# A change to a kernel

A Trainium2 kernel in raw Bass. Each change is traced through the code before it is run; then its result is given, and at the end why.

## The inputs

From the reference program:

~~~python
kernel_name = 'mk_recurrent_d2_jaxref_r8_9d55b3'
~~~

The reference program's inputs, by name, type and shape:

~~~text
L0_attn_x: float32 [1, 2048, 128]
L0_attn_W: float32 [256, 128]
L0_ffn_conv_w: float32 [128, 128, 3]
L0_ffn_conv_b: float32 [128]
L0_ffn_wqkv: float32 [384, 128]
L0_ffn_bqkv: float32 [384]
L0_ffn_wo: float32 [128, 128]
L0_ffn_bo: float32 [128]
L0_ffn_ln1_g: float32 [128]
L0_ffn_ln1_b: float32 [128]
L0_ffn_gate_w: float32 [128, 8]
L0_ffn_gate_b: float32 [8]
L0_ffn_w1: float32 [8, 128, 512]
L0_ffn_b1: float32 [8, 512]
L0_ffn_w2: float32 [8, 512, 128]
L0_ffn_b2: float32 [8, 128]
L0_ffn_ln2_g: float32 [128]
L0_ffn_ln2_b: float32 [128]
L1_attn_w_norm: float32 [128]
L1_attn_W_in: float32 [512, 128]
L1_attn_W_dt: float32 [256, 256]
L1_attn_b_dt: float32 [256]
L1_attn_W_out: float32 [128, 256]
L1_ffn_Wr: float32 [128, 16]
L1_ffn_br: float32 [16]
L1_ffn_W1: float32 [16, 128, 512]
L1_ffn_W3: float32 [16, 128, 512]
L1_ffn_W2: float32 [16, 512, 128]
L1_ffn_gamma: float32 [16, 128]
L1_ffn_beta: float32 [16, 128]
~~~

## The kernel

This version passes the check below. Parts that the changes do not touch are left out, as marked.

~~~python
from contextlib import ExitStack
import concourse.bass as bass
from concourse import mybir
ALU = mybir.AluOpType
ACT = mybir.ActivationFunctionType
AX = mybir.AxisListType
F32 = mybir.dt.float32
BF16 = mybir.dt.bfloat16
U32 = mybir.dt.uint32
P = 128
N = 2048
T = N // P
CH = 512
C = N // CH
TC = CH // P
# ... lines 16 to 18 left out
PARTS = 3
# ... lines 20 to 25 left out
VW = 32
# ... lines 27 to 30 left out
SLOTS = 3
EARLY = 3
E0, F0 = 8, 512
E1, F1 = 16, 512
FT = F0 // P
NT = 16 * -(-((2 * N + (P - 1) * E1) // P) // 16)
# ... lines 37 to 64 left out
W_RING = 4
PICK = 32
class Chain:
    def __init__(self, eng, sem):
        self.eng, self.sem, self.base, self.n = eng, sem, 0, 0
# ... lines 70 to 72 left out
    def settle(self):
        self.eng.wait_ge(self.sem, self.base + self.n)
    def step(self, ins):
        self.did(ins)
        self.settle()
    def total(self):
# ... lines 79 to 83 left out
        self.at = {step: i + 1 for i, step in enumerate(steps)}
        self.total = len(steps)
    def n(self, step, c):
        return self.at[step, c]
class Steps:
    def __init__(self, **steps):
        self.banks, self.before, at = steps, {}, 0
# ... lines 91 to 93 left out
        self.total = at
    def n(self, step, c=None):
        return self.before[step] + (self.banks[step] if c is None else c + 1)
def bank_of(n):
    return (n - 1) % 8
def build(nc, x, mats, cols, rows, b2, gains, pick, tri, ones, w1, w2, w_in, w_out, out):
    with ExitStack() as ctx:
        def sb(name, shape, dt=F32):
            return ctx.enter_context(nc.sbuf_tensor(name, shape, dt))
        def sem(name):
            return ctx.enter_context(nc.semaphore(name))
# ... lines 105 to 109 left out
        big = sb("big", [P, 12 * N])
# ... lines 111 to 129 left out
        gains_sb = sb("gains_sb", [2 * E1, 3 * P])
        pick_sb = sb("pick_sb", [PARTS * PICK, E0 * P], BF16)
        w_bufs = sb("w_bufs", [P, QUADS, F0])
        w1_buf, w2_buf = w_bufs[:, 0:2, :], w_bufs[:, 2:4, :]
# ... lines 134 to 145 left out
        probs = [ctx_sb[:, :, :].rearrange("p t d -> p (t d)").rearrange("p (s q) -> p s q", s=TC),
                 xnT[:, 0:N].rearrange("p (s q) -> p s q", s=TC),
# ... lines 148 to 150 left out
        x1T = xnT[:, 0:N]
# ... lines 152 to 155 left out
        p_stack = xcT[0:PARTS * PICK, 0:N // 2].bitcast(BF16)
        h_relu = xcT[:, N // 2:N].rearrange("p (s q) -> p s q", s=2)
        h_wt = ctx_sb[:, :, :].rearrange("p t d -> p (t d)").rearrange("p (s q) -> p s q", s=4)
        pT = tmpT[0:E0, :]
        xn2 = xn
        xn2T = tmpT
        hN = ctx_sb
# ... lines 163 to 169 stand in the diff
        tri_bf = sb("tri_bf", [P, 2 * P], BF16)
        rms = sb("rms", [P, T])
        route = w1_buf[:, :, :].rearrange("p a f -> p (a f)")
        rp, place = (route[:, i * T * E1:(i + 1) * T * E1].rearrange("p (t e) -> p t e", t=T) for i in range(2))
        tot, upto = (route[:, i * T * E1:(i + 1) * T * E1].rearrange("p (e t) -> p e t", t=T) for i in range(2, 4))
# ... lines 175 to 183 left out
        of_tile = [a.bitcast(BF16).rearrange("p (t n) -> p t n", t=T) for a in (
# ... lines 185 to 187 left out
        wgt = sb("wgt", [P, 2, T])
        hot = w2_buf[:, 0, :].rearrange("p (k t e) -> p k t e", k=2, t=T)
        hot_w = late[:, N // 2:N // 2 + T * 2 * E1].rearrange("p (t e) -> p t e", t=T)
        hot_wT = ctx_sb[0:2 * E1, :, :].rearrange("p t d -> p (t d)")
        mask = sb("mask", [P, T, E1], BF16)
        reset = sb("reset", [P, E1, T])
        n_tiles = sb("n_tiles", [P, E1])
        end = sb("end", [P, E1])
        pos = sb("pos", [P, 2, T])
        pos_i = sb("pos_i", [P, 2, T], U32)
# ... lines 198 to 207 stand in the diff
        y_st = sb("y_st", [P, RING, 6])
        y_rstd = sb("y_rstd", [P, RING])
        spare = col_sb[:, COLS["spare"][0]:COLS["spare"][1]]
        xn_dram = nc.dram_tensor("xn_dram", [N, P], F32, kind="Internal").ap()
        yt_dram = nc.dram_tensor("yt_dram", [3 * N + NT * P, P], F32, kind="Internal").ap()
        PS = ctx.enter_context(nc.psum_tensor("PS", [P, 8, CH], F32))
        parts_dram = nc.dram_tensor("parts_dram", [2, PARTS, P, N], BF16, kind="Internal").ap()
# ... lines 215 to 217 left out
        def mat(name):
            return mat_sb[:, MATS[name][0]:MATS[name][1]]
        def col(name, i=0):
            return col_sb[:, COLS[name][0] + i:COLS[name][0] + i + 1]
        def row(name):
            return row_sb[:, ROWS[name][0]:ROWS[name][1]]
        ident = mat("ident")
# ... lines 225 to 288 left out
        p_mm = sem("p_mm")
        y_mm = sem("y_mm")
        r_dve = sem("r_dve")
        wall_in = sem("wall_in")
# ... lines 293 to 299 stand in the diff
        norm3 = sem("norm3")
        rms_sum = sem("rms_sum")
        rms_root = sem("rms_root")
        rms_inv = sem("rms_inv")
# ... lines 304 to 306 left out
        mask_set = sem("mask_set")
        pos_set = sem("pos_set")
        hot_w_set = sem("hot_w_set")
        te_set = sem("te_set")
# ... lines 311 to 318 stand in the diff
        xt_mm = sem("xt_mm")
        xt_act = sem("xt_act")
        g_mm = sem("g_mm")
        g_act = sem("g_act")
# ... lines 323 to 347 left out
        PROJ = Order(("T", 0), ("T", 1), ("X", 0), ("T", 2), ("X", 1), ("T", 3), ("X", 2), ("X", 3),
                     *(("K", c) for c in range(C)), *(("Q", c) for c in range(C)), *(("V", c) for c in range(C)),
                     *(("GD", i) for i in range(2 * C)))
        GD_BANKS = (7, 0, 1, 2)
        FIRST, OTHERS = slice(0, CH), slice(CH, N)
        POST_MM = Steps(O=C, Y=C, G=1, p=C, s=2)
        P_BANKS, S_BANKS = (1, 2, 3, 7), (6, 0)
        POST_ACT = Steps(Y=C, p=C, s=2)
        POST_DVE = Steps(O=C, G=1)
        HB, PB = 4, 6
        SUM_MM = Steps(R=C, S=C)
# ... lines 359 to 365 stand in the diff
        def key_tile(s, r):
            return r % 2 * (T // 2) + 2 * s + r // 2
        def load_queries(eng, h, landed):
            for g in range(2):
                for a, (at, times) in enumerate(((0, 3), (3, 3), (6, 1))):
                    rows_of = slice(g * GROUP + at * DH, g * GROUP + (at + times) * DH)
                    eng.dma_start(q_all[rows_of, h, FIRST],
                                  parts_dram[0, a, h * DH:(h + 1) * DH, FIRST].partition_broadcast(times))\
                        .then_inc(landed, 16)
        def load_keys(eng, h, g):
            keys = slice(g * KEYS, (g + 1) * KEYS)
            for at, upto in ((0, 3), (3, 3), (6, 1)):
                rows_of = slice(g * GROUP + at * DH, g * GROUP + (at + upto) * DH)
                eng.dma_start(k_all[rows_of, h, :], parts_dram[1, 0:upto, h * DH:(h + 1) * DH, keys])\
                    .then_inc(k_in[h % 4], 16)
        def load_chunk(eng, qc, p):
            a = (0, 0, 0, 1, 1, 1, 2)[p]
            at = slice(qc * CH, (qc + 1) * CH)
            for g in range(2):
                rows_of = slice(g * GROUP + p * DH, g * GROUP + (p + 1) * DH)
                eng.dma_start(q_all[rows_of, :, at], parts_dram[0, a, :, at].rearrange("(h d) n -> d h n", h=H))\
# ... lines 387 to 395 stand in the diff
            for c in range(C):
                sp.dma_start(x_sb[:, c * TC:(c + 1) * TC, :], xv[:, c * TC:(c + 1) * TC, :]).then_inc(x_in[c], 16)
            sp.wait_ge(mats_in, 16)
            sp.dma_start(mat_sb[:, MATS_1:MATS_W], mats[:, MATS_1:MATS_W]).then_inc(mats2_in, 16)
# ... lines 400 to 449 left out
            def spread_inverses(qc):
# ... lines 451 to 454 left out
                sp.dma_start(o_inv, inv_dram[qc].unsqueeze(0).broadcast_to([DH, H, CH])).then_inc(inv_back, 16)
# ... lines 456 to 469 left out
            for par in range(2):
                sp.dma_start(w1_buf[:, par, :], w1[par]).then_inc(w1_in[par], 16)
                sp.dma_start(w2_buf[:, par, :], w2[par]).then_inc(w2_in[par], 16)
            sp.wait_ge(post_mm, 1)
            for k in range(2):
                w = E1 * F1 // 2
                sp.dma_start(big[:, k * w:(k + 1) * w], w_out[:, k * w:(k + 1) * w]).then_inc(wall_in, 16)
            for e in range(2, E0, 2):
                for par in range(2):
                    sp.wait_ge(h_mm, C * FT * (e + par - 1))
                    sp.dma_start(w1_buf[:, par, :], w1[e + par]).then_inc(w1_in[par], 16)
                    sp.wait_ge(y_mm, C * FT * (e + par - 1))
                    sp.dma_start(w2_buf[:, par, :], w2[e + par]).then_inc(w2_in[par], 16)
# ... lines 483 to 486 left out
            sp.wait_ge(te_set, 1)
            for n in range(NT):
                if n >= W_RING:
                    sp.wait_ge(g_mm, n - W_RING + 1)
# ... lines 491 to 497 stand in the diff
                for k, y in enumerate((y1, y2)):
                    at = k * N + c * CH
                    sp.dma_start(y[:, c * TC:(c + 1) * TC, :],
                                 yt_dram[at:at + CH, :].rearrange("(t p) d -> p t d", p=P)).then_inc(rows_back[c], 16)
# ... lines 502 to 507 left out
        def _(pool):
# ... lines 509 to 511 left out
            nc.gpsimd.memset(xnT[:, N + 1:N + 2], 0.0).then_inc(edges_set, 1)
# ... lines 513 to 522 left out
            def mix_gates(c):
                at = slice(c * CH, (c + 1) * CH)
                pool.wait_ge(gates_set, 2 * (c + 1))
                ch.step(nc.gpsimd.tensor_tensor(sT[:, at], sT[:, at], sig_h[:, at], ALU.add))
                nc.gpsimd.tensor_tensor(sT[:, at], sT[:, at], gate_z[:, at], ALU.mult).then_inc(gru_mix, 1)
            def split_maxima(b):
                pool.wait_ge(mx_used, 2 * TC * (b + 1))
                m = neg_m[:, b % 2, :]
                for u in range(TC):
                    ch.did(nc.gpsimd.tensor_scalar(m[:, u:u + 1], mx[:, b % 2, 2 * u:2 * u + 1],
                                                   mx[:, b % 2, 2 * u + 1:2 * u + 2], -1.0, ALU.max, ALU.mult))
# ... lines 534 to 540 left out
                nc.gpsimd.tensor_tensor(m_cols[:, 2 * TC:3 * TC], m_rest[:, :], zeros[:, :], ALU.add).then_inc(mp_ready, 1)
            def sum_quads(qc):
                at = slice(qc * CH, (qc + 1) * CH)
                pool.wait_ge(den_back, 16 * (qc + 1))
                for j in range(1, QUADS - 1):
                    ch.step(nc.gpsimd.tensor_tensor(den[:, 0, :], den[:, 0, :], den[:, j, :], ALU.add))
                nc.gpsimd.tensor_tensor(den[:, 0, :], den[:, 0, :], den[:, QUADS - 1, :], ALU.add).then_inc(den_sum, 1)
                pool.wait_ge(o_back, 16 * (qc + 1))
                ch.step(nc.gpsimd.tensor_tensor(ctxT[:, at], o_parts[:, 0, :], o_parts[:, 1, :], ALU.add))
                ch.step(nc.gpsimd.tensor_tensor(ctxT[:, at], ctxT[:, at], o_parts[:, 2, :], ALU.add))
                nc.gpsimd.tensor_tensor(ctxT[:, at], ctxT[:, at], o_parts[:, 3, :], ALU.add).then_inc(parts_sum, 1)
            def scale_sum(qc):
                at = slice(qc * CH, (qc + 1) * CH)
                pool.wait_ge(inv_back, 16 * (qc + 1))
                nc.gpsimd.tensor_tensor(ctxT[:, at], ctxT[:, at], o_inv, ALU.mult).then_inc(ctx_ready, 1)
# ... lines 556 to 576 left out
            sum_quads(C - 1)
            scale_sum(C - 1)
            pool.wait_ge(rms_inv, 1)
            pool.wait_ge(norm3, T)
# ... lines 581 to 596 stand in the diff
                pool.indirect_dma_start(xt[:, n % XT, :], None, xn_dram[:, :],
                                        bass.IndirectOffsetOnAxis(ap=token[:, n:n + 1], axis=0))\
                    .then_inc(xt_in[n % XT], 16)
            def scatter_outputs(i):
# ... lines 601 to 613 left out
        def _(act):
# ... lines 615 to 625 left out
            def copy_turned(c):
# ... lines 627 to 630 left out
                nc.scalar.copy(xnT[:, 1 + c * CH:1 + (c + 1) * CH], PS[:, bank_of(n), :]).then_inc(proj_act, 1)
# ... lines 632 to 664 left out
            for c in range(C):
# ... lines 666 to 669 left out
                nc.scalar.copy(V[:, c * TC:(c + 1) * TC, :, 0:DH],
                               PS[:, bank_of(n), :].rearrange("p (t h d) -> p t h d", t=TC, h=H)).then_inc(proj_act, 1)
            act.wait_ge(split_done, 3)
            for c in range(C):
# ... lines 674 to 676 left out
                bank = PS[:, GD_BANKS[2 * c % C], :]
                nc.scalar.activation(sig_h[:, at], bank, ACT.Relu, scale=-1.0).then_inc(relu_set, 1)
                nc.scalar.activation(sT[:, at], bank, ACT.Relu).then_inc(proj_act, 1)
                n = PROJ.n("GD", 2 * c + 1)
                act.wait_ge(proj_mm, n)
                bank = PS[:, GD_BANKS[(2 * c + 1) % C], :]
                nc.scalar.activation(gate_z[:, at], bank, ACT.Sigmoid).then_inc(gates_set, 1)
                nc.scalar.activation(gate_c[:, at], bank, ACT.Sigmoid, scale=-1.0).then_inc(proj_act, 1)
# ... lines 685 to 713 left out
            for c in range(C):
                if c + 1 < C:
                    root(1, c + 1)
                act.wait_ge(post_mm, POST_MM.n("Y", c))
# ... lines 718 to 728 left out
            def rectify(e, c, f):
# ... lines 730 to 733 left out
                act.nop().then_inc(bias_seen, 1)
# ... lines 735 to 760 left out
            for c in range(C):
                act.wait_ge(norm2, c + 1)
                nc.scalar.activation(x1[:, c * TC:(c + 1) * TC, :], x1[:, c * TC:(c + 1) * TC, :], ACT.Silu)\
                    .then_inc(silu0, 1)
            root(3, 0)
            for c in range(C):
# ... lines 767 to 771 left out
                act.wait_ge(second_mm, SECOND_MM.n("A", c))
                nc.scalar.copy(xn2T[:, c * CH:(c + 1) * CH], PS[:, bank_of(SECOND_MM.n("A", c)), :]).then_inc(second_act, 1)
            act.wait_ge(rms_inv, 1)
            act.wait_ge(norm3, T)
            for t in range(T // 2):
                nc.scalar.activation(hN[:, t, :], xn2[:, t, :], ACT.Copy, scale=rms[:, t:t + 1]).then_inc(h_norm, 1)
            act.wait_ge(route_exp, 1)
            nc.scalar.activation(rp[:, :, :], rp[:, :, :], ACT.Exp).then_inc(route_exp, 1)
            for c in range(C):
                act.wait_ge(second_mm, SECOND_MM.n("B", c))
                nc.scalar.activation(hT[:, c * CH:(c + 1) * CH], PS[:, bank_of(SECOND_MM.n("B", c)), :], ACT.Copy,
                                     scale=col("w_norm")).then_inc(second_act, 1)
            for j in range(2):
                for c in range(C):
                    n = SECOND_MM.n("UW"[j], c)
                    act.wait_ge(second_mm, n)
                    nc.scalar.activation(u[j][:, c * CH:(c + 1) * CH], PS[:, bank_of(n), :], ACT.Silu)\
                        .then_inc(second_act, 1)
            for j in range(2):
# ... lines 791 to 809 stand in the diff
                    act.wait_ge(g_mm, n - 3)
                nc.scalar.copy(xtT[:, n % 4, :], PS[:, XB, 0:P]).then_inc(xt_act, 1)
            def gate_slots(n):
                act.wait_ge(g_mm, n + 1)
                if n >= 4:
                    act.wait_ge(yt_mm, n - 3)
                nc.scalar.activation(hidT[:, n % 4, :], PS[:, H1B + n % 2, :], ACT.Silu).then_inc(g_act, 1)
            def roots(i):
# ... lines 818 to 824 stand in the diff
            for n in range(NT):
                if n + 1 < NT:
                    gate_slots(n + 1)
                if n + 3 < NT:
# ... lines 829 to 832 left out
            for c in range(C):
                act.wait_ge(hot_mm, c + 1)
                nc.scalar.copy(hot_wT[:, c * CH:(c + 1) * CH], PS[0:2 * E1, c, :]).then_inc(hot_act, 1)
# ... lines 836 to 840 left out
            for c in range(C):
                act.wait_ge(mixed, c + 1)
                nc.scalar.activation(y1[:, c * TC:(c + 1) * TC, :], y1[:, c * TC:(c + 1) * TC, :], ACT.Silu)\
                    .then_inc(silu1, 1)
        @block.vector
        def _(dve):
            ch = Chain(dve, dve_chain)
            v = nc.vector
            def norm_stats(tiles, c):
# ... lines 850 to 855 left out
                v.tensor_scalar(rstd[:, c * TC:(c + 1) * TC], moments[:, c * TC:(c + 1) * TC, 1], EPS, None,
                                ALU.add).then_inc(ln_var, 1)
            def norm_apply(out_buf, tiles, c, calls, tile_done):
                dve.wait_ge(ln_std, C * calls + c + 1)
                ch.step(v.reciprocal(rstd[:, c * TC:(c + 1) * TC], rstd[:, c * TC:(c + 1) * TC]))
                for i in range(TC):
                    t = c * TC + i
                    v.tensor_scalar(out_buf[:, t, :], tiles[:, i, :], moments[:, t, 0:1], rstd[:, t:t + 1],
                                    ALU.subtract, ALU.mult).then_inc(tile_done, 1)
            def chunk(buf, c):
                return buf[:, c * TC:(c + 1) * TC, :]
# ... lines 867 to 872 left out
            def take_rest(step, c):
# ... lines 874 to 877 left out
                v.scalar_tensor_tensor(full[:, at], PS[:, bank_of(n), :], col(bias), parts[:, 0, at],
                                       ALU.add, ALU.subtract).then_inc(rest_set, 1)
# ... lines 880 to 891 left out
            def maxima(g):
# ... lines 893 to 895 left out
                for half in range(2):
                    dve.wait_ge(mx_ready, 2 * g + half + 1)
                    v.tensor_reduce(mx[:, b % 2, 2 * u + half:2 * u + half + 1],
                                    PS[:, MB + 2 * half:MB + 2 * half + 2, :].rearrange("p b n -> p (b n)"),
                                    AX.X, ALU.max).then_inc(mx_used, 1)
# ... lines 901 to 917 left out
            dve.wait_ge(proj_act, PROJ.total)
            v.tensor_tensor_scan(sT[:, :], gate_c[:, :], sT[:, :], 0.0, ALU.mult, ALU.add).then_inc(gru_done, 1)
# ... lines 920 to 926 left out
            for c in range(C + 1):
# ... lines 928 to 930 left out
                if c > 0:
                    norm_apply(x1, projected(c - 1), c - 1, 1, ln1_done)
                    dve.wait_ge(ln1_done, c * TC)
                    dve.nop().then_inc(post_dve, 1)
            dve.wait_ge(post_mm, POST_MM.n("G"))
            v.tensor_tensor(gate_p[:, :, :], PS[:, bank_of(POST_MM.n("G")), 0:T * E0].rearrange("p (t e) -> p t e", e=E0),
                            row("gate_b").unsqueeze(1).broadcast_to([P, T, E0]), ALU.add).then_inc(post_dve, 1)
# ... lines 938 to 944 left out
            v.tensor_tensor(gate_p[:, :, :], gate_p[:, :, :], gate_s[:, :].unsqueeze(2).broadcast_to([P, T, E0]),
                            ALU.mult).then_inc(pp_ready, 1)
# ... lines 947 to 953 left out
            dve.nop().then_inc(pp_ready, 1)
# ... lines 955 to 977 left out
            def gain_shift(c):
                dve.wait_ge(norm2_tiles, (c + 1) * TC)
                ch.step(v.tensor_tensor(chunk(x1, c), chunk(x1, c), bc("ln2_g"), ALU.mult))
                v.tensor_tensor(chunk(x1, c), chunk(x1, c), bc("ln2_b"), ALU.add).then_inc(norm2, 1)
# ... lines 982 to 999 left out
            for c in range(C):
# ... lines 1001 to 1003 left out
                v.tensor_tensor(chunk(x1, c), chunk(x1, c),
                                PS[:, bank_of(n), :].rearrange("p (t d) -> p t d", t=TC),
                                ALU.mult).then_inc(sum_dve, 1)
                dve.wait_ge(sum_dve, c + 1)
                v.tensor_tensor(chunk(x_sb, c), chunk(x_sb, c), chunk(x1, c), ALU.add).then_inc(x_ready, 1)
# ... lines 1009 to 1015 left out
            v.tensor_scalar(rms[:, :], rms[:, :], EPS, None, ALU.add).then_inc(rms_sum, 1)
            dve.wait_ge(rms_root, 1)
            v.reciprocal(rms[:, :], rms[:, :]).then_inc(rms_inv, 1)
            def over_e(a):
                return a.unsqueeze(2).broadcast_to([P, T, E1])
            dve.wait_ge(second_mm, SECOND_MM.n("L"))
            v.tensor_tensor(rp[:, :, :], PS[:, bank_of(SECOND_MM.n("L")), 0:T * E1].rearrange("p (t e) -> p t e", e=E1),
                            row("br").unsqueeze(1).broadcast_to([P, T, E1]), ALU.add).then_inc(second_dve, 1)
            dve.wait_ge(second_dve, SECOND_DVE.n("L"))
            ch.step(v.tensor_reduce(rs[:, :], rp[:, :, :], AX.X, ALU.max))
            v.tensor_tensor(rp[:, :, :], rp[:, :, :], over_e(rs[:, :]), ALU.subtract).then_inc(route_exp, 1)
# ... lines 1027 to 1040 left out
            for k in range(2):
                ch.did(v.tensor_tensor(wgt[:, k, :], top[:, :, k], rs[:, :], ALU.mult))
                ch.did(v.tensor_tensor(hot[:, k, :, :], row("iota")[:, 0:E1].unsqueeze(1).broadcast_to([P, T, E1]),
                                       over_e(top_f[:, k, :]), ALU.is_equal))
            ch.settle()
            v.tensor_tensor(mask[:, :, :], hot[:, 0, :, :], hot[:, 1, :, :], ALU.add).then_inc(mask_set, 1)
            n = SECOND_MM.n("K")
            dve.wait_ge(second_mm, n)
            kb = PS[:, bank_of(n), :].rearrange("p (a t e) -> p a t e", a=2, t=T)
            ch.step(v.tensor_copy(tot[:, :, :], kb[:, 1, :, :].rearrange("p t e -> p e t")))
            ch.step(v.tensor_tensor_scan(upto[:, :, :].rearrange("p e t -> p (e t)"),
                                         reset[:, :, :].rearrange("p e t -> p (e t)"),
                                         tot[:, :, :].rearrange("p e t -> p (e t)"), 0.0, ALU.mult, ALU.add))
            ch.step(v.tensor_scalar(te_thr[:, :], row("iota")[:, 0:T], float(P), None, ALU.mult))
            ch.step(v.tensor_tensor(place[:, :, :].rearrange("p t e -> p (t e)").rearrange("p (e t) -> p e t", e=E1),
                                    upto[:, :, T - 1:T].broadcast_to([P, E1, T]),
                                    te_thr[:, :].unsqueeze(1).broadcast_to([P, E1, T]), ALU.is_gt))
            ch.step(v.tensor_reduce(n_tiles[:, :], place[:, :, :].rearrange("p t e -> p (t e)")
                                    .rearrange("p (e t) -> p e t", e=E1), AX.X, ALU.add))
            ch.step(v.tensor_tensor_scan(end[:, :], reset[:, 0, 1:2].broadcast_to([P, E1]), n_tiles[:, :], 0.0,
                                         ALU.mult, ALU.add))
            ch.step(v.tensor_tensor(upto[:, :, :], upto[:, :, :], tot[:, :, :], ALU.subtract))
            ch.step(v.tensor_tensor(n_tiles[:, :], end[:, :], n_tiles[:, :], ALU.subtract))
            ch.step(v.scalar_tensor_tensor(upto[:, :, :], n_tiles[:, :].unsqueeze(2).broadcast_to([P, E1, T]), float(P),
                                           upto[:, :, :], ALU.mult, ALU.add))
            v.tensor_tensor(place[:, :, :], upto[:, :, :].rearrange("p e t -> p t e"), kb[:, 0, :, :],
                            ALU.add).then_inc(second_dve, 1)
            dve.wait_ge(second_dve, SECOND_DVE.n("K"))
            for k in range(2):
                ch.step(v.tensor_tensor(rp[:, :, :], hot[:, k, :, :], place[:, :, :], ALU.mult))
                ch.step(v.tensor_reduce(pos[:, k, :], rp[:, :, :], AX.X, ALU.add))
            v.tensor_copy(pos_i[:, :, :], pos[:, :, :]).then_inc(pos_set, 1)
            dve.wait_ge(pos_set, 1)
            ch.did(v.tensor_scalar(near_i[:, :, :], pos_i[:, :, :], P - 1, None, ALU.bitwise_and))
            ch.did(v.tensor_scalar(far_i[:, :, :], pos_i[:, :, :], 7, None, ALU.logical_shift_right))
            ch.settle()
            ch.did(v.tensor_copy(far[:, :, :], far_i[:, :, :]))
            ch.did(v.tensor_copy(near[:, :, :], near_i[:, :, :]))
            ch.settle()
# ... lines 1080 to 1101 stand in the diff
                ch.step(v.scalar_tensor_tensor(u[j][:, :], lam[j][:, :], 1.0, u[j][:, :], ALU.subtract, ALU.mult))
                v.tensor_tensor_scan(lam[j][:, :], lam[j][:, :], u[j][:, :], 0.0, ALU.mult, ALU.subtract)\
                    .then_inc(lam_scan, 1)
            def place_tokens():
                n = SECOND_MM.n("R")
                dve.wait_ge(second_mm, n)
                v.tensor_copy(found[:, :], PS[:, bank_of(n), 0:2 * NT]).then_inc(second_dve, 1)
                dve.wait_ge(second_dve, SECOND_DVE.n("R"))
                ch.step(v.scalar_tensor_tensor(slot_f[:, :], found[:, 0:NT], float(P), found[:, NT:2 * NT],
                                               ALU.mult, ALU.add))
                ch.step(v.scalar_tensor_tensor(slot_f[:, :], slot_f[:, :], float(P), spare, ALU.subtract, ALU.subtract))
                ch.step(v.scalar_tensor_tensor(slot_f[:, :], found[:, 0:NT], 1.0, slot_f[:, :], ALU.min, ALU.mult))
                ch.step(v.tensor_tensor(slot_f[:, :], slot_f[:, :], spare, ALU.add))
# ... lines 1115 to 1134 stand in the diff
            def take_output(n):
                r = n % RING
                dve.wait_ge(yt_mm, n + 1)
                if n >= RING:
                    dve.wait_ge(y_out, 16 * (n - RING + 1))
                v.tensor_copy(y_ring[:, r, :], PS[:, YB + n % 2, 0:P]).then_inc(yt_dve, 1)
# ... lines 1141 to 1143 left out
                for group in GROUPS:
                    if n == group[-1]:
                        at = slice(group[0] % RING, r + 1)
                        v.tensor_scalar(y_rstd[:, at], y_mom[:, at, 1], EPS, None, ALU.add).then_inc(y_var, 1)
            def finish_outputs(i):
                dve.wait_ge(y_std, i + 1)
                at = slice(GROUPS[i][0] % RING, GROUPS[i][-1] % RING + 1)
                ch.step(v.reciprocal(y_rstd[:, at], y_rstd[:, at]))
                for n in GROUPS[i]:
                    r = n % RING
                    last = v.tensor_scalar(y_ring[:, r, :], y_ring[:, r, :], y_mom[:, r, 0:1], y_rstd[:, r:r + 1],
                                           ALU.subtract, ALU.mult)
                    if n < GROUPS[i][-1]:
                        ch.did(last)
                ch.settle()
                last.then_inc(y_norm, 1)
            dve.wait_ge(te_set, 1)
            multiply(0)
            for n in range(NT):
                if n + 1 < NT:
# ... lines 1164 to 1169 stand in the diff
            finish_outputs(len(GROUPS) - 4)
            take_output(NT - 1)
            for i in range(len(GROUPS) - 3, len(GROUPS)):
                finish_outputs(i)
            for c in range(C):
# ... lines 1175 to 1179 left out
                ch.did(v.tensor_tensor(chunk(y1, c), chunk(y1, c), g1, ALU.mult))
                ch.did(v.tensor_tensor(chunk(y2, c), chunk(y2, c), g2, ALU.mult))
                ch.settle()
                ch.step(v.tensor_tensor(chunk(y1, c), chunk(y1, c), chunk(y2, c), ALU.add))
                v.tensor_tensor(chunk(y1, c), chunk(y1, c), chunk_shift(c), ALU.add).then_inc(mixed, 1)
            for c in range(C):
                dve.wait_ge(silu1, c + 1)
                ch.step(v.tensor_tensor(chunk(y1, c), chunk(y1, c), chunk(s1, c), ALU.mult))
                v.tensor_tensor(chunk(x_sb, c), chunk(x_sb, c), chunk(y1, c), ALU.add).then_inc(done, 1)
        @block.tensor
        def _(pe):
            pe.wait_ge(ident_in, 16)
            def transposes(c):
                def mms(bank):
                    for i in range(TC):
                        pe.wait_ge(xn_ready, c * TC + i + 1)
                        last = pe.transpose(bank[:, i * P:(i + 1) * P], xn[:, c * TC + i, :], ident)
                    return last
                return mms
            def conv(c):
                def mms(bank):
                    pe.wait_ge(proj_act, PROJ.n("T", min(c + 1, C - 1)))
                    for k in range(3):
                        last = pe.matmul(bank, mat("conv")[:, k * P:(k + 1) * P], xnT[:, c * CH + k:c * CH + k + CH],
                                         start=(k == 0), stop=(k == 2))
                    return last
# ... lines 1206 to 1209 left out
            def values(c):
                def mms(bank):
                    pe.matmul(bank, ones_row[:, :], row("bv")[0:1, :], start=True, stop=False)
                    for i in range(TC):
                        t = c * TC + i
                        last = pe.matmul(bank[:, i * P:(i + 1) * P], xcT[:, t * P:(t + 1) * P],
                                         mat("qkv")[:, 2 * P:3 * P], start=False, stop=(i == TC - 1))
                    return last
                return mms
            def first(step, c, mms):
                mms(PS[:, bank_of(PROJ.n(step, c)), :]).then_inc(proj_mm, 1)
# ... lines 1221 to 1230 left out
            for c in range(C):
                pe.wait_ge(proj_act, PROJ.n("X", c))
# ... lines 1233 to 1241 left out
            def gates(i):
# ... lines 1243 to 1250 left out
                project(mat("gru")[:, at:at + P], xnT[:, 1:N + 1])(i // 2)(PS[:, GD_BANKS[i % C], :]).then_inc(proj_mm, 1)
            def maxima_half(g, half):
# ... lines 1253 to 1265 left out
                for k in range(2):
                    rows_of = slice(k * GROUP, k * GROUP + MROW)
                    mm = pe.matmul(PS[:, MB + 2 * half + k, :], q_all[rows_of, h, t * P:(t + 1) * P],
                                   k_all[rows_of, h, half * CH:(half + 1) * CH], start=True, stop=True)
                mm.then_inc(mx_ready, 1)
# ... lines 1271 to 1282 left out
            def weigh_values(i):
# ... lines 1284 to 1288 left out
                for r in range(TC):
                    at = (key_tile(s, r) * H + h) * VROW
                    mm = pe.matmul(PS[VW * r:VW * (r + 1), PVB, :], v_cols[:, at:at + VW], probs[i % SLOTS][:, r, :],
                                   start=(s == 0), stop=(s == TC - 1))
                mm.then_inc(pv_done, 1)
# ... lines 1294 to 1301 left out
            pe.wait_ge(proj_act, PROJ.total)
# ... lines 1303 to 1324 left out
            def fill(step, c, mms):
                mms(PS[:, bank_of(POST_MM.n(step, c)), :]).then_inc(post_mm, 1)
            def turn_tiles(src):
                def mms(bank):
                    for i in range(TC):
                        last = pe.transpose(bank[:, i * P:(i + 1) * P], src(i), ident)
                    return last
                return mms
            for c in range(C):
                def mms(bank):
                    for i in range(TC):
                        at = slice((c * TC + i) * P, (c * TC + i + 1) * P)
                        last = pe.matmul(bank[:, i * P:(i + 1) * P], ctxT[:, at], mat("wo"), start=False,
                                         stop=(i == TC - 1))
                    return last
                pe.wait_ge(ctx_ready, c + 1)
                fill("O", c, mms)
            def gate(c):
                pe.wait_ge(post_act, POST_ACT.n("Y", c))
                for t in range(c * TC, (c + 1) * TC):
                    last = pe.matmul(PS[:, bank_of(POST_MM.n("G")), t * E0:(t + 1) * E0], x1T[:, t * P:(t + 1) * P],
# ... lines 1346 to 1351 left out
                fill("Y", c, turn_tiles(lambda i: x1[:, c * TC + i, :]))
# ... lines 1353 to 1373 left out
            def add_up(e, par, c, f, loads, last):
# ... lines 1375 to 1378 left out
                pe.matmul(PS[:, c, :], w2_buf[:, par, f * P:(f + 1) * P], h_wt[:, f, :],
                          start=(isinstance(e, int) and e == 0 and f == 0),
                          stop=last and f == FT - 1).then_inc(y_mm, 1)
            def fill(step, c, mms):
                mms(PS[:, bank_of(SUM_MM.n(step, c)), :]).then_inc(sum_mm, 1)
# ... lines 1384 to 1401 left out
            for c in range(C):
                def mms(bank):
                    for i in range(TC):
                        last = pe.transpose(bank[0:E0, i * P:(i + 1) * P], gate_p[:, c * TC + i, :], ident)
                    return last
                mms(PS[:, P_BANKS[c], :]).then_inc(post_mm, 1)
            pe.wait_ge(pp_ready, 2)
            pe.wait_ge(post_dve, POST_DVE.total)
            for c in range(2):
                def mms(bank):
                    for i in range(2 * TC):
                        last = pe.transpose(bank[0:PARTS * PICK, i * P // 2:(i + 1) * P // 2].bitcast(BF16),
                                            gate_parts[:, c * 2 * TC + i, :], ident_bf[:, :])
                    return last
                mms(PS[:, S_BANKS[c], :]).then_inc(post_mm, 1)
            pe.wait_ge(post_act, POST_ACT.total)
# ... lines 1418 to 1429 left out
            def fill(step, c, mms):
                mms(PS[:, bank_of(SECOND_MM.n(step, c)), :]).then_inc(second_mm, 1)
            pe.wait_ge(sum_act, C)
            pe.wait_ge(sum_dve, C)
            def logits(c):
                pe.wait_ge(second_act, SECOND_ACT.n("A", c))
                for t in range(c * TC, (c + 1) * TC):
                    last = pe.matmul(PS[:, bank_of(SECOND_MM.n("L")), t * E1:(t + 1) * E1], xn2T[:, t * P:(t + 1) * P],
# ... lines 1438 to 1444 left out
            logits(C - 1).then_inc(second_mm, 1)
# ... lines 1446 to 1450 left out
                fill("B", c, turn_tiles(lambda i: hN[:, c * TC + i, :]))
# ... lines 1452 to 1454 left out
            for c in range(C):
                pe.wait_ge(second_act, SECOND_ACT.n("B", c))
                if c == C - 1:
                    pe.wait_ge(second_dve, SECOND_DVE.n("L"))
                fill("U", c, from_h(0, c))
            def count(bank):
                m = mask[:, :, :].rearrange("p t e -> p (t e)")
                pe.matmul(bank[:, 0:T * E1], tri_bf[:, 0:P], m, start=True, stop=True)
                return pe.matmul(bank[:, T * E1:2 * T * E1], tri_bf[:, P:2 * P], m, start=True, stop=True)
            pe.wait_ge(mask_set, 1)
            fill("K", 0, count)
            for c in range(C):
                if c == C - 1:
                    pe.wait_ge(second_act, SECOND_ACT.n("U", 0))
                fill("W", c, from_h(1, c))
            for j in range(2):
                for c in range(C):
                    def mms(bank):
                        for i in range(2):
                            at = (i * 2 + j) * P
                            last = pe.matmul(bank, mat("wdt")[:, at:at + P], u[i][:, c * CH:(c + 1) * CH],
                                             start=(i == 0), stop=(i == 1))
                        return last
                    i = j * C + c
                    if j == 0:
                        pe.wait_ge(second_act, SECOND_ACT.n("W", c))
                    if i == C - 1:
                        pe.wait_ge(second_dve, SECOND_DVE.n("K"))
                    fill("M", i, mms)
            def find_slots(bank):
                for k in range(2):
                    pe.wait_ge(in_tile_set, k + 1)
                    pe.wait_ge(of_tile_set, k + 1)
                    for t in range(T):
                        last = pe.matmul(bank[:, 0:2 * NT], in_tile[:, k, t, :], of_tile[k][:, t, :],
                                         start=(k == 0 and t == 0), stop=(k == 1 and t == T - 1))
                return last
            pe.wait_ge(second_act, SECOND_ACT.n("M", 0))
            fill("R", 0, find_slots)
            for j in range(2):
                for c in range(C):
                    i = j * C + c
                    pe.wait_ge(second_act, SECOND_ACT.n("M", min(i + 1, 2 * C - 1)))
# ... lines 1498 to 1515 stand in the diff
                pe.wait_ge(xt_in[n % XT], 16 * (n // XT + 1))
                if n > 0:
                    pe.wait_ge(xt_act, n)
                pe.transpose(PS[:, XB, 0:P], xt[:, n % XT, :], ident).then_inc(xt_mm, 1)
            def hidden_slots(n):
# ... lines 1521 to 1524 left out
                for b, w in ((H1B, 0), (H3B, F1)):
                    for f in range(0, F1, P):
                        mm = pe.matmul(PS[:, b + n % 2, f:f + P], w_ring[:, n % W_RING, w + f:w + f + P],
                                       xtT[:, n % 4, :], start=True, stop=True)
                mm.then_inc(g_mm, 1)
            def outputs(n):
                e = expert(n)
                pe.wait_ge(g_dve, n + 1)
                if n >= 2:
                    pe.wait_ge(yt_dve, n - 1)
                for f in range(F1 // P):
                    mm = pe.matmul(PS[:, YB + n % 2, 0:P], hidT[:, n % 4, f * P:(f + 1) * P],
                                   big[:, bass.ds(e * F1 + f * P, P)],
# ... lines 1538 to 1544 stand in the diff
                turn_slots(n)
            hidden_slots(0)
# ... lines 1547 to 1552 stand in the diff
                    turn_slots(n + 3)
            outputs(NT - 1)
            pe.wait_ge(hot_w_set, 2)
            pe.wait_ge(yt_mm, NT)
            pe.wait_ge(g_act, NT)
            pe.wait_ge(g_dve, NT)
            for c in range(C):
                for i in range(TC):
                    mm = pe.transpose(PS[0:2 * E1, c, i * P:(i + 1) * P], hot_w[:, c * TC + i, :], ident)
                mm.then_inc(hot_mm, 1)
            pe.wait_ge(yt_dve, NT)
            pe.wait_ge(xt_act, NT)
            for c in range(C):
                pe.wait_ge(hot_act, c + 1)
                for i in range(TC):
                    at = slice((c * TC + i) * P, (c * TC + i + 1) * P)
                    mm = pe.matmul(PS[:, C + c, i * P:(i + 1) * P], hot_wT[:, at], gains_sb[:, 2 * P:3 * P],
                                   start=True, stop=True)
                mm.then_inc(shift_mm, 1)
# ... lines 1572 to 1576 left out
_OUTS = [((N, P), "float32")]
# ... lines 1578 to 1632 left out
~~~

## The check

Each version is built for the chip and then run in the instruction-level simulator with its race detector on. The run must end, and the outputs must be finite and agree with the reference within bounds. A version can fail by a data race, a semaphore race, a deadlock, NaN or inf, wrong values, a read of memory that it has not written, or a refusal by the build. The simulator fills memory that was never written with NaN and refuses most reads of bytes that still belong to an earlier tile. The race detector takes semaphore waits and drains, with what follows from them, as order. Queue order serves between TensorE's matmuls and transposes, except in the row-tile case below; on another engine it does not order a compute instruction's write after an earlier compute instruction's read, whatever the distance. It also counts as data races, when nothing orders them, two engines on one PSUM bank and 32-partition quadrant, reads included; two matmuls from different row tiles of one tiling mode into one bank and quadrant; and two Pool instructions in which different Q7 cores both read or both write the same 16 partitions, the cores being counted from each operand's start partition. A wait on an engine's compute instruction covers its earlier compute instructions. Most reads of SBUF or PSUM bytes last written under another tensor's name are refused, padding included.

## Change 1, to the kernel above

~~~diff
--- before.py
+++ after.py
@@ -163,7 +163,7 @@
         hT = xnT[:, 0:N]
         u = [sT, xcT]
         lam = [tmpT, ctx_sb[:, :, :].rearrange("p t d -> p (t d)")]
-        z_tmp = [w1_buf[:, 0, :], w1_buf[:, 1, :], w2_buf[:, 0, :], w2_buf[:, 1, :]]
+        z_all = big[:, 7 * N:9 * N].rearrange("p (i q) -> p i q", q=CH)
         s1 = sT[:, :].rearrange("p (t d) -> p t d", t=T)
         y1 = xcT[:, :].rearrange("p (t d) -> p t d", t=T)
         y2 = tmpT[:, :].rearrange("p (t d) -> p t d", t=T)
@@ -198,10 +198,10 @@
         te_thr = sb("te_thr", [P, T])
         te = sb("te", [P, NT])
         te_i = sb("te_i", [1, NT], U32)
-        te_cmp = hN[:, 0:NT * E1 // P, :].rearrange("p a b -> p (a b)").rearrange("p (t e) -> p t e", e=E1)
+        te_cmp = big[:, 9 * N:9 * N + NT * E1].rearrange("p (t e) -> p t e", e=E1)
         w_ring = big[:, E1 * F1:E1 * F1 + W_RING * W_IN].rearrange("p (s f) -> p s f", s=W_RING)
         xt = late[:, 0:XT * P].rearrange("p (s w) -> p s w", s=XT)
-        xtT = w1_buf[:, 1, :].rearrange("p (s d) -> p s d", s=4)
+        xtT = big[:, 10 * N:10 * N + 4 * P].rearrange("p (s d) -> p s d", s=4)
         hidT = v_cols[:, 0:4 * CH].rearrange("p (s f) -> p s f", s=4)
         y_ring = xnT[:, 0:RING * P].rearrange("p (s d) -> p s d", s=RING)
         y_mom = sb("y_mom", [P, RING, 2])
@@ -293,7 +293,6 @@
         w_ring_in = [sem(f"w_ring_in{i}") for i in range(W_RING)]
         xn_out = sem("xn_out")
         far_set = sem("far_set")
-        number_set = sem("number_set")
         in_tile_set = sem("in_tile_set")
         of_tile_set = sem("of_tile_set")
         token_set = sem("token_set")
@@ -311,8 +310,7 @@
         second_mm = sem("second_mm")
         second_act = sem("second_act")
         second_dve = sem("second_dve")
-        z0_used = sem("z0_used")
-        z1_used = sem("z1_used")
+        gated = sem("gated")
         s_gated = sem("s_gated")
         lam_scan = sem("lam_scan")
         xt_in = [sem(f"xt_in{i}") for i in range(4)]
@@ -359,7 +357,7 @@
         SECOND_MM = Steps(A=C, L=1, B=C, U=C, K=1, W=C, M=2 * C, R=1, Z=2 * C, Y=C)
         SECOND_ACT = Steps(A=C, B=C, U=C, W=C, M=2 * C, Z=2 * C)
         SECOND_DVE = Steps(L=1, K=1, R=1, Y=C)
-        H1B, H3B, XB, YB = 0, 2, 5, 6
+        H1B, H3B, S1B, XB, YB = 0, 2, 4, 5, 6
         SB, MB, PVB = 0, SLOTS, SLOTS + 4
         def block_of(b):
             return b // H, b % H
@@ -387,9 +385,6 @@
                     .then_inc(chunk_in, 16)
         def chunk_shift(c):
             return big[:, c * CH:(c + 1) * CH].rearrange("p (t d) -> p t d", t=TC)
-        def z_memory_free(eng):
-            eng.wait_ge(z0_used, C)
-            eng.wait_ge(z1_used, C)
         @block.sync
         def _(sp):
             xv = x.rearrange("(t p) d -> p t d", p=P)
@@ -491,7 +486,6 @@
                 e = sp.value_load(te_i[0:1, bass.ds(n, 1)], min_val=0, max_val=E1 - 1)
                 sp.dma_start(w_ring[:, n % W_RING, :].unsqueeze(1),
                              w_in[bass.ds(e, 1), :, :].rearrange("e p f -> p e f")).then_inc(w_ring_in[n % W_RING], 16)
-            z_memory_free(sp)
             sp.wait_ge(s_gated, C)
             sp.wait_ge(y_out, 16 * NT)
             for c in range(C):
@@ -581,16 +575,6 @@
             for t in range(T // 2, T):
                 nc.gpsimd.tensor_scalar(hN[:, t, :], xn2[:, t, :], rms[:, t:t + 1], None, ALU.mult)\
                     .then_inc(h_norm_pool, 1)
-            for k in range(2):
-                pool.wait_ge(far_set, k + 1)
-                nc.gpsimd.tensor_tensor(of_tile[k][:, :, 0:NT], of_tile[k][:, :, NT:2 * NT],
-                                        row("iota")[:, k * T + 1:(k + 1) * T + 1].unsqueeze(2).broadcast_to([P, T, NT]),
-                                        ALU.mult).then_inc(number_set, 1)
-            pool.wait_ge(lam_scan, 1)
-            for c in range(C):
-                pool.wait_ge(second_act, SECOND_ACT.n("Z", c))
-                nc.gpsimd.tensor_tensor(lam[0][:, c * CH:(c + 1) * CH], lam[0][:, c * CH:(c + 1) * CH], z_tmp[c],
-                                        ALU.mult).then_inc(z0_used, 1)
             def gather_slots(n):
                 if n >= XT:
                     pool.wait_ge(xt_mm, n - XT + 1)
@@ -791,19 +775,12 @@
                 for c in range(C):
                     n = SECOND_MM.n("M", j * C + c)
                     act.wait_ge(second_mm, n)
-                    if j:
-                        act.wait_ge(te_set, 1)
                     nc.scalar.activation(lam[j][:, c * CH:(c + 1) * CH], PS[:, bank_of(n), :], ACT.Sigmoid,
                                          bias=col("b_dt", j)).then_inc(second_act, 1)
-            act.wait_ge(pos_set, 1)
-            act.wait_ge(hot_w_set, 2)
-            for j in range(2):
-                for c in range(C):
-                    n = SECOND_MM.n("Z", j * C + c)
-                    act.wait_ge(second_mm, n)
-                    if j:
-                        act.wait_ge(z0_used, c + 1)
-                    nc.scalar.activation(z_tmp[c], PS[:, bank_of(n), :], ACT.Silu).then_inc(second_act, 1)
+            for i in range(2 * C):
+                n = SECOND_MM.n("Z", i)
+                act.wait_ge(second_mm, n)
+                nc.scalar.activation(z_all[:, i, :], PS[:, bank_of(n), :], ACT.Silu).then_inc(second_act, 1)
             def copy_slots(n):
                 act.wait_ge(xt_mm, n + 1)
                 if n >= XT:
@@ -818,7 +795,6 @@
                 act.wait_ge(y_var, i + 1)
                 at = slice(GROUPS[i][0] % RING, GROUPS[i][-1] % RING + 1)
                 nc.scalar.activation(y_rstd[:, at], y_rstd[:, at], ACT.Sqrt).then_inc(y_std, 1)
-            z_memory_free(act)
             for n in range(3):
                 copy_slots(n)
             gate_slots(0)
@@ -1080,22 +1056,20 @@
             for k in range(2):
                 v.tensor_tensor(of_tile[k][:, :, NT:2 * NT], row("iota")[:, 0:NT].unsqueeze(1).broadcast_to([P, T, NT]),
                                 far[:, k, :].unsqueeze(2).broadcast_to([P, T, NT]), ALU.is_equal).then_inc(far_set, 1)
-            for k in range(2):
                 v.tensor_tensor(in_tile[:, k, :, :], row("iota").unsqueeze(1).broadcast_to([P, T, P]),
                                 near[:, k, :].unsqueeze(2).broadcast_to([P, T, P]), ALU.is_equal).then_inc(in_tile_set, 1)
-                dve.wait_ge(number_set, k + 1)
+                dve.wait_ge(far_set, k + 1)
+                ch.step(v.tensor_tensor(of_tile[k][:, :, 0:NT], of_tile[k][:, :, NT:2 * NT],
+                                        row("iota")[:, k * T + 1:(k + 1) * T + 1].unsqueeze(2).broadcast_to([P, T, NT]),
+                                        ALU.mult))
                 v.tensor_scalar(of_tile[k][:, :, NT:2 * NT], of_tile[k][:, :, NT:2 * NT], col("token"), None, ALU.mult)\
                     .then_inc(of_tile_set, 1)
-            for k in range(2):
-                v.tensor_tensor(hot_w[:, :, k * E1:(k + 1) * E1], hot[:, k, :, :], over_e(wgt[:, k, :]), ALU.mult)\
-                    .then_inc(hot_w_set, 1)
-            dve.wait_ge(second_act, SECOND_ACT.n("B"))
-            dve.wait_ge(second_mm, SECOND_MM.n("B"))
-            ch.step(v.tensor_tensor(te_cmp, row("iota")[:, 0:NT].unsqueeze(2).broadcast_to([P, NT, E1]),
-                                    end[:, :].unsqueeze(1).broadcast_to([P, NT, E1]), ALU.is_ge))
-            ch.step(v.tensor_reduce(te[:, :], te_cmp, AX.X, ALU.add))
-            ch.step(v.tensor_scalar(te[:, :], te[:, :], float(E1 - 1), None, ALU.min))
-            v.tensor_copy(te_i[:, :], te[0:1, :]).then_inc(te_set, 1)
+            def name_experts():
+                ch.step(v.tensor_tensor(te_cmp, row("iota")[:, 0:NT].unsqueeze(2).broadcast_to([P, NT, E1]),
+                                        end[:, :].unsqueeze(1).broadcast_to([P, NT, E1]), ALU.is_ge))
+                ch.step(v.tensor_reduce(te[:, :], te_cmp, AX.X, ALU.add))
+                ch.step(v.tensor_scalar(te[:, :], te[:, :], float(E1 - 1), None, ALU.min))
+                v.tensor_copy(te_i[:, :], te[0:1, :]).then_inc(te_set, 1)
             def recur(j):
                 dve.wait_ge(second_mm, SECOND_MM.n("M"))
                 dve.wait_ge(second_act, SECOND_ACT.n("M", j * C + C - 1))
@@ -1115,20 +1089,25 @@
                 ch.step(v.tensor_copy(dest[:, :], slot_f[:, :]))
                 v.tensor_scalar(token[:, :], dest[:, :], N - 1, None, ALU.bitwise_and).then_inc(token_set, 1)
             recur(0)
+            name_experts()
             place_tokens()
             recur(1)
-            dve.wait_ge(lam_scan, 2)
-            for c in range(C):
-                dve.wait_ge(second_act, SECOND_ACT.n("Z", C + c))
-                v.tensor_tensor(lam[1][:, c * CH:(c + 1) * CH], lam[1][:, c * CH:(c + 1) * CH], z_tmp[c],
-                                ALU.mult).then_inc(z1_used, 1)
-            for c in range(C):
-                n = SECOND_MM.n("Y", c)
-                dve.wait_ge(second_mm, n)
-                v.tensor_tensor(chunk(s1, c), PS[:, bank_of(n), :].rearrange("p (t d) -> p t d", t=TC),
+            def gate_states(c):
+                dve.wait_ge(lam_scan, 2)
+                for j in range(2):
+                    dve.wait_ge(second_act, SECOND_ACT.n("Z", j * C + c))
+                    v.tensor_tensor(lam[j][:, c * CH:(c + 1) * CH], lam[j][:, c * CH:(c + 1) * CH], z_all[:, j * C + c, :],
+                                    ALU.mult).then_inc(gated, 1)
+            def take_states(c):
+                dve.wait_ge(second_mm, SECOND_MM.n("Y", c))
+                v.tensor_tensor(chunk(s1, c), PS[:, S1B, :].rearrange("p (t d) -> p t d", t=TC),
                                 chunk(xn2, c), ALU.add).then_inc(second_dve, 1)
-            dve.wait_ge(second_dve, SECOND_DVE.n("Y"))
-            dve.nop().then_inc(s_gated, C)
+            def weigh_experts():
+                dve.wait_ge(second_dve, SECOND_DVE.n("Y"))
+                for k in range(2):
+                    v.tensor_tensor(hot_w[:, :, k * E1:(k + 1) * E1], hot[:, k, :, :], over_e(wgt[:, k, :]), ALU.mult)\
+                        .then_inc(hot_w_set, 1)
+                dve.nop().then_inc(s_gated, C)
             def multiply(n):
                 dve.wait_ge(g_act, n + 1)
                 v.tensor_tensor(hidT[:, n % 4, :], hidT[:, n % 4, :], PS[:, H3B + n % 2, :], ALU.mult).then_inc(g_dve, 1)
@@ -1164,6 +1143,12 @@
                     multiply(n + 1)
                 if n > 0:
                     take_output(n - 1)
+                if n < C:
+                    gate_states(n)
+                if 3 <= n < 3 + C:
+                    take_states(n - 3)
+                if n == 3 + C:
+                    weigh_experts()
                 for i, group in enumerate(GROUPS):
                     if n == group[-1] + 3 and i < len(GROUPS) - 4:
                         finish_outputs(i)
@@ -1498,18 +1483,16 @@
                     if i == 2 * C - 1:
                         pe.wait_ge(second_dve, SECOND_DVE.n("R"))
                     fill("Z", i, from_h(2 + j, c))
-            for c in range(C):
-                def mms(bank):
-                    for i in range(TC):
-                        at = slice((c * TC + i) * P, (c * TC + i + 1) * P)
-                        for j in range(2):
-                            last = pe.matmul(bank[:, i * P:(i + 1) * P], lam[j][:, at],
-                                             mat("wout")[:, j * P:(j + 1) * P], start=(j == 0), stop=(j == 1))
-                    return last
-                pe.wait_ge(z0_used, c + 1)
-                pe.wait_ge(z1_used, c + 1)
-                pe.wait_ge(second_act, SECOND_ACT.n("Z", c))
-                fill("Y", c, mms)
+            def states_out(c):
+                pe.wait_ge(gated, 2 * (c + 1))
+                if c > 0:
+                    pe.wait_ge(second_dve, SECOND_DVE.n("Y", c - 1))
+                for i in range(TC):
+                    at = slice((c * TC + i) * P, (c * TC + i + 1) * P)
+                    for j in range(2):
+                        mm = pe.matmul(PS[:, S1B, i * P:(i + 1) * P], lam[j][:, at],
+                                       mat("wout")[:, j * P:(j + 1) * P], start=(j == 0), stop=(j == 1))
+                mm.then_inc(second_mm, 1)
             def expert(n):
                 return pe.value_load(te_i[0:1, bass.ds(n, 1)], min_val=0, max_val=E1 - 1)
             def turn_slots(n):
@@ -1538,7 +1521,6 @@
                                    start=(f == 0), stop=(f == F1 // P - 1))
                 mm.then_inc(yt_mm, 1)
             pe.wait_ge(second_act, SECOND_ACT.total)
-            pe.wait_ge(second_dve, SECOND_DVE.total)
             pe.wait_ge(te_set, 1)
             pe.wait_ge(wall_in, 32)
             for n in range(3):
@@ -1547,6 +1529,8 @@
             for n in range(NT):
                 if n + 1 < NT:
                     hidden_slots(n + 1)
+                if 2 <= n < 2 + C:
+                    states_out(n - 2)
                 if n > 0:
                     outputs(n - 1)
                 if n + 3 < NT:
~~~

### Trace

1. The hunks in order.
- `z_tmp` (four 512-column pieces in `w1_buf`/`w2_buf`) becomes `z_all`, in `big` at 7N:9N.
- `te_cmp` moves from `hN` to `big` at 9N, and `xtT` from `w1_buf` to `big` at 10N.
- `number_set`, `z0_used` and `z1_used` go; `gated` comes.
- `S1B = 4` names PSUM bank 4.
- `z_memory_free` and its two calls go.
- Pool loses the `of_tile` product and the first gating.
- ACT loses its waits on `te_set`, `pos_set`, `hot_w_set` and `z0_used`; all eight Z results go to `z_all`.
- DVE takes over the `of_tile` product. `name_experts` follows `recur(0)`.
- Gating, `take_states` and `weigh_experts` become functions called from DVE's expert loop.
- PE's Y block becomes `states_out(c)`, called in PE's expert loop for n = 2 to 5. The wait for `SECOND_DVE.total` goes.

2. Space in `big`, 12N = 24576 columns. NT: (4096 + 127*16)//128 = 47, rounded up to 48. `te_cmp` takes 768 columns from 18432, ending at 19200. `z_all` is 14336:18432. `xtT` is 20480:20992. The expert weights occupy 0:8192 and `w_ring` starts at 8192; W_IN is left out, but the matmul slices use w up to F1 + F1 = 1024 columns, which would end the ring at 12288. These ranges are disjoint as printed. Whether a left-out alias such as `of_tile` or `in_tile` lies in 7N:12N cannot be seen.

3. Writers before readers in the new regions. `z_all[:, i, :]` is written by ACT with an increment of `second_act`; `gate_states` waits `SECOND_ACT.n("Z", j * C + c)`. `te_cmp` is written, then settled by `ch.step`, then reduced. `xtT` is written by `copy_slots`. All are views of `big` itself. The reads are covered.

4. Do the removed ACT waits expose a write to `lam[1]` (`ctx_sb`, also `hN`)? The sigmoid waits `second_mm` for M, and PE issued the B transposes that read `hN` earlier. `te_cmp` no longer sits there, so `te_set` guards nothing on these lines. The old waits on `pos_set` and `hot_w_set` protected `rp`, `place` and `hot` from `z_tmp`; Z has left those buffers, and `hot` can stay until `weigh_experts`.

5. The `of_tile` order on DVE: the comparison increments `far_set`, and `dve.wait_ge(far_set, k + 1)` precedes the product. `ch.step` settles the product before the in-place scaling by `col("token")`. The write after the read is therefore ordered by that settle.

6. Banks. Steps before Z total 4+1+4+4+1+4+8+1 = 27, so Z uses counts 28 to 35. Count 29 falls in bank 4. PE waits `SECOND_ACT.total` before the expert phase, so ACT has read bank 4. The experts use banks 0 to 3 and 5 to 7. Reuse of bank 4 by `states_out(c)` for c > 0 waits `second_dve` for Y of c - 1, after DVE's read. No bank conflict is visible.

7. `s1` is `u[0]`; does `take_states` overwrite it too early? `gate_states` first waits `lam_scan` at 2, which covers both scans, and `second_mm` for Y covers PE's reads. `sp` waits `s_gated`, raised by C after all Y additions, before it loads over `xcT` and `tmpT`. Those hold.

8. Now the interleaving. Can PE and DVE advance together? Per trip n, PE runs `hidden_slots(n + 1)`, then `states_out(n - 2)`, `outputs(n - 1)`, `turn_slots(n + 3)`. DVE runs `multiply(n + 1)`, `take_output(n - 1)`, `gate_states(n)`, `take_states(n - 3)`.

Trip 0: PE computes hidden 1; DVE multiplies 1 and runs `gate_states(0)`, so `gated` is 2.
Trip 1: PE runs `outputs(0)`, `yt_mm` = 1; DVE takes output 0 and gates chunk 1, `gated` = 4.
Trip 2: PE runs `hidden_slots(3)`, then `states_out(0)`, which waits `gated` at 2, already met, with no `second_dve` wait as c = 0. It raises `second_mm` to 36. `outputs(1)` brings `yt_mm` to 2. DVE's `take_output(1)` waits `yt_mm` at 2 and passes; `gate_states(2)` brings `gated` to 6.

9. Trip 3 on PE: `hidden_slots(4)`, then `states_out(1)`. `gated` at 4 is met. Next is `pe.wait_ge(second_dve, SECOND_DVE.n("Y", c - 1))`, for Y 0. `Steps(L=1, K=1, R=1, Y=C)` gives 3 + 1 = 4. `second_dve` has 3 from L, K and R. The fourth increment comes only from `take_states(0)`.

`take_states(0)` runs on DVE when `3 <= n < 3 + C`, so at n = 3. In that trip it stands behind `take_output(2)`, which begins `dve.wait_ge(yt_mm, n + 1)`, thus `yt_mm` at 3. The third increment of `yt_mm` is made by `outputs(2)`, which PE calls at n = 3 as `outputs(n - 1)`, after `states_out(1)`.

So PE waits for DVE's `take_states(0)`, DVE waits in `take_output(2)` for PE's `outputs(2)`, and that stands behind PE's wait.

10. Could another path break the cycle? `yt_mm` is incremented in `outputs` alone among the printed lines, and trips 0 to 2 call it for 0 and 1 only. Both waits are in each queue's program order, and neither queue can pass a blocked wait: the Trainium skill's tensor engine page lets PE pull weight loads ahead, but matmuls stay in program order. ACT, Pool and `sp` increment neither `second_dve` nor `yt_mm` on printed lines. Timing does not matter; the cycle forms on every schedule.

11. Remaining places: `weigh_experts` at n = 7 and the later `hot_w_set` wait come after the stall. `name_experts` writes `te_cmp` before `find_slots` is known to be done, which matters only if an unseen alias lies at 9N.

12. Weighing: the unseen layout of `big` allows a possible race, but the printed lines show none. The wait cycle in trip 3, between `states_out(1)` and `take_output(2)`, is certain. The forecast is that the run hangs there.

Verdict before the run: it deadlocks (chance of passing: 3 in 100).

### Result

The version deadlocked.

~~~text
DeadlockException: Deadlock detected!
simulate(): machine quiescent with 40 timeline(s) still parked — deadlock:
  core 0 I-15473: parked on SemWait { wait: SyncWait { sync_type: semaphore, id: 201, ant_name: Some("second_dve"), wait_mode: sem_ge_imm, wait_value: Some(4), wait_reg: None }, receive_overhead_ns: 29 }
  core 0 I-2855: parked on SemWait { wait: SyncWait { sync_type: semaphore, id: 209, ant_name: Some("xt_mm"), wait_mode: sem_ge_imm, wait_value: Some(7), wait_reg: None }, receive_overhead_ns: 8 }
  core 0 I-6212: parked on SemWait { wait: SyncWait { sync_type: semaphore, id: 209, ant_name: Some("xt_mm"), wait_mode: sem_ge_imm, wait_value: Some(7), wait_reg: None }, receive_overhead_ns: 4 }
  core 0 I-8633: parked on SemWait { wait: SyncWait { sync_type: semaphore, id: 214, ant_name: Some("yt_mm"), wait_mode: sem_ge_imm, wait_value: Some(3), wait_reg: None }, receive_overhead_ns: 7 }
[cut]
~~~

## Trying a fix

Step 9 found this: `second_dve` parked at 4 is `states_out(1)`; `yt_mm` at 3 is `take_output(2)`. The `xt_mm` waits at 7 stand behind PE's missing `turn_slots(6)`. The list is cut. Calling `outputs(n - 1)` before `states_out(n - 2)` supplies `yt_mm` first.

~~~diff
--- before.py
+++ after.py
@@ -1530,8 +1530,8 @@
                 if n + 1 < NT:
                     hidden_slots(n + 1)
+                if n > 0:
+                    outputs(n - 1)
                 if 2 <= n < 2 + C:
                     states_out(n - 2)
-                if n > 0:
-                    outputs(n - 1)
                 if n + 3 < NT:
                     turn_slots(n + 3)
~~~

In trips 3 to 5 `outputs(n - 1)` needs only `multiply(n - 1)` and `take_output(n - 3)`, both from earlier DVE trips. DVE then passes `take_output(n - 1)` and reaches `take_states(n - 3)`, which frees `states_out(n - 2)`. Counts and banks are unchanged: Y stays in bank 4 and outputs use 6 and 7. The remaining risk is a race over left-out aliases in `big` or `late`, hidden until now by the stall. Chance of passing: 77 in 100.

The patched version passed the check.

The pass confirms that the new order in PE's loop ends the wait cycle and that no alias in `big` or `late` trips this check; the patched version was not run on a chip. The patch cures the fault with no added semaphore wait. `states_out(n - 2)` now stands behind `outputs(n - 1)` and its wait on `g_dve`. By the printed lines, `take_states` ahead of `take_output` on DVE would do too; that was not run.

## Why change 1 failed

The deciding rule is program order within a queue: a queue stopped at a wait cannot reach the later instruction that would free it.

In the passing kernel all Y work came before the expert loop, and its counts 36 to 39 used four banks, so no chunk had to wait for DVE's read of the chunk before.

A chip would hang too: the Trainium skill's hang page names an unsatisfiable set of semaphore waits as a cause.

The trace in hindsight. The forecast before the run was right, and step 9 decided it, with step 10 closing the other ways out. Step 3 says of the new regions "The reads are covered", but PE's wait before reading `xtT` in `hidden_slots` is among left-out lines, so that part was assumed. Steps 2 and 11 left open an unseen alias in 7N:12N of `big`. The patched version keeps those addresses and the place of `name_experts`, and the check found no fault there.

To carry over. When a phase is spread over the trips of another loop on two engines, list each engine's waits and increments trip by trip in issue order, and check that no wait stands ahead of the instruction on which the other engine's answering increment depends, starting at the first trip where a reuse wait applies.
